# A change to a kernel

A Trainium2 kernel in raw Bass for eight cores. Each change is traced through the code before it is run; then its result is given, and at the end why.

## The inputs

From the reference program:

~~~python
kernel_name = 'mk_seq_postln_d1_jaxref_r8_890d24'
_drawn_inputs = setup_inputs
def setup_inputs(seed: int=0):
    np.random.seed(seed)
    _w = jnp.asarray
    def _L0_attn_setup():
        import jax, jax.numpy as jnp
        import numpy as np
        B, S, HID = (2, 256, 256)
        NH, D_NOPE, D_ROPE, D_Q, D_V, LORA = (16, 128, 64, 192, 128, 64)
        SCALE = D_Q ** (-0.5)
        EPS = 1e-06
        def _rms_norm(x, weight, eps=EPS):
            xf = x.astype(jnp.float32)
            var = jnp.mean(xf * xf, axis=-1, keepdims=True)
            return (weight * (xf * jax.lax.rsqrt(var + eps))).astype(x.dtype)
        def _rotate_half(x):
            half = x.shape[-1] // 2
            return jnp.concatenate([-x[..., half:], x[..., :half]], axis=-1)
        key = jax.random.key(seed)
        ks = jax.random.split(key, 5)
        return {'hidden_states': jax.random.normal(ks[0], (B, S, HID), dtype=jnp.float32), 'Wq': jax.random.normal(ks[1], (NH * D_Q, HID), dtype=jnp.float32) * 0.02, 'Wkva': jax.random.normal(ks[2], (LORA + D_ROPE, HID), dtype=jnp.float32) * 0.02, 'kv_a_norm_weight': jnp.ones((LORA,), dtype=jnp.float32), 'Wkvb': jax.random.normal(ks[3], (NH * (D_NOPE + D_V), LORA), dtype=jnp.float32) * 0.02, 'Wo': jax.random.normal(ks[4], (HID, NH * D_V), dtype=jnp.float32) * 0.02, 'cos': jnp.ones((1, D_ROPE), dtype=jnp.float32), 'sin': jnp.zeros((1, D_ROPE), dtype=jnp.float32)}
    _L0_attn_in = _L0_attn_setup()
    def _L0_ffn_setup():
        import jax, jax.numpy as jnp
        import numpy as np
        DIM_IN = 256
        DIM_HIDDEN = 1024
        key = jax.random.key(seed)
        k_x, k_g, k_u, k_d = jax.random.split(key, 4)
        s_in = 1.0 / np.sqrt(DIM_IN)
        s_hid = 1.0 / np.sqrt(DIM_HIDDEN)
        x = jax.random.normal(k_x, (4, 256, DIM_IN), dtype=jnp.float32)
        w_gate = jax.random.uniform(k_g, (DIM_HIDDEN, DIM_IN), jnp.float32, -s_in, s_in)
        w_up = jax.random.uniform(k_u, (DIM_HIDDEN, DIM_IN), jnp.float32, -s_in, s_in)
        w_down = jax.random.uniform(k_d, (DIM_IN, DIM_HIDDEN), jnp.float32, -s_hid, s_hid)
        return {'x': x, 'w_gate': w_gate, 'w_up': w_up, 'w_down': w_down}
    _L0_ffn_in = _L0_ffn_setup()
    _d = {'L0_attn_hidden_states': _L0_attn_in['hidden_states'], 'L0_attn_Wq': _L0_attn_in['Wq'], 'L0_attn_Wkva': _L0_attn_in['Wkva'], 'L0_attn_kv_a_norm_weight': _L0_attn_in['kv_a_norm_weight'], 'L0_attn_Wkvb': _L0_attn_in['Wkvb'], 'L0_attn_Wo': _L0_attn_in['Wo'], 'L0_attn_cos': _L0_attn_in['cos'], 'L0_attn_sin': _L0_attn_in['sin'], 'L0_ffn_w_gate': _L0_ffn_in['w_gate'], 'L0_ffn_w_up': _L0_ffn_in['w_up'], 'L0_ffn_w_down': _L0_ffn_in['w_down']}
    _x0 = _d['L0_attn_hidden_states']
    _d['L0_attn_hidden_states'] = jax.random.normal(jax.random.fold_in(jax.random.key(seed), 1), (8, 256, 256), dtype=_x0.dtype)
    del _x0
    return _d
def setup_inputs(seed=0):
    import zlib
    import numpy as np
    out = dict(_drawn_inputs(seed))
    spreads = {'L0_attn_kv_a_norm_weight': (1.0, 0.6),
     'L0_attn_cos': (1.0, 0.6),
     'L0_attn_sin': (0.0, 0.8)}
    factors = {'L0_attn_Wq': 8.0}
    for name, (base, spread) in spreads.items():
        noise = np.random.default_rng([zlib.crc32(name.encode()), seed]).standard_normal(out[name].shape)
        drawn = base * np.exp(spread * noise) if base else spread * noise
        out[name] = jnp.asarray(drawn.astype(out[name].dtype))
    for name, factor in factors.items():
        out[name] = (out[name] * factor).astype(out[name].dtype)
    return out
~~~

## The kernel

This version passes the check below. Parts that the changes do not touch are left out, as marked.

~~~python
from contextlib import ExitStack
import numpy as np
import concourse.bass as bass
from concourse import mybir
from concourse.alu_op_type import AluOpType as ALU
F32 = mybir.dt.float32
F32R = mybir.dt.float32r
ACT = mybir.ActivationFunctionType
N_CORES = 8
P = 128
S, HID = 256, 256
NH, NOPE, ROPE, DV, LORA = 16, 128, 64, 128, 64
DQ = NOPE + ROPE
FF = 1024
NT = S // P
NC = HID // P
NP = NH // 2
NJ = FF // P
NL = 4
ND = 2
WF = 2 * 2 * NC * P
A_SLOTS, B_SLOTS, F_SLOTS = 4, 3, 3
PROJECTED = {NP - 2: [0], NP - 1: [1, 2, 3]}
SPLIT_IN = [[], [0], [1], [2], [3], [4], [], []]
FIRST_POOL = 5
TURNED = 4
BY_TOKENS = 4
SCALE = float(DQ) ** -0.5
RMS_EPS = 1e-6
LN_EPS = 1e-5
MASKED = -3.0e38
TOP = 3.4e38
CAUSAL = 3 * P
WA_K, WA_PE, WA = 2 * HID, 2 * HID + 2 * LORA, 2 * HID + 2 * LORA + NC * 2 * ROPE
HALF = ROPE // 2
AT_SIN, AT_NORM, LINE = ROPE, 2 * ROPE, 2 * ROPE + LORA
ROW_SAME, ROW_SWAP, ROW = LORA, LORA + ROPE, LORA + 2 * ROPE
XW = NC * (S + P)
WB_O, WB = 2 * LORA, 2 * LORA + 2 * HID
def layer(nc, xw_in, x_in, line_in, wa, wb, wff, out):
    with ExitStack() as ctx:
        def sb(name, shape, dt=F32):
            return ctx.enter_context(nc.sbuf_tensor(name, shape, dt))
        def pb(name, shape):
            return ctx.enter_context(nc.psum_tensor(name, shape, F32))
        def sem(name):
            return ctx.enter_context(nc.semaphore(name))
        warm = sb("warm", [P, S], F32R)
        ident = sb("ident", [P, P])
# ... lines 50 to 62 left out
        b_hi, b_lo = (sb(f"b_{n}", [P, NP, HID], F32R) for n in ("hi", "lo"))
# ... lines 64 to 67 left out
        xt_hi, xt_lo = (sb(f"xt_{n}", [P, NC, S], F32R) for n in ("hi", "lo"))
        ckv = sb("ckv", [P, NT, P])
        squares = sb("squares", [P, NT, LORA])
        ssq, msq, rms = (sb(n, [P, NT]) for n in ("ssq", "msq", "rms"))
        kt = sb("kt", [P, P])
        kt_hi, kt_lo = (sb(f"kt_{n}", [P, S], F32R) for n in ("hi", "lo"))
        at = sb("at", [P, HID])
        q0 = sb("q0", [P, 2, 2, P])
        q1_hi, q1_lo = (sb(f"q1_{n}", [P, 2, 2, P], F32R) for n in ("hi", "lo"))
        prob = sb("prob", [P, 2, 2, CAUSAL])
        nmax, rowsum, rrow = (sb(n, [P, 2, 2, NT]) for n in ("nmax", "rowsum", "rrow"))
        pt = sb("pt", [P, 2, CAUSAL])
        o_hi, o_lo = (sb(f"o_{n}", [P, NP, S], F32R) for n in ("hi", "lo"))
        x_tok = sb("x_tok", [P, NT, HID])
        stats = sb("stats", [P, NT, 6])
        moments = sb("moments", [P, NT, 2])
        vareps, rstd = sb("vareps", [P, NT]), sb("rstd", [P, NT])
        x1, y = sb("x1", [P, NT, HID]), sb("y", [P, NT, HID])
# ... lines 86 to 91 left out
        s_ps = [pb(f"s_ps{h}", [P, 512]) for h in range(2)]
        t_ps = [pb(f"t_ps{h}", [P, 512]) for h in range(2)]
        o_ps = pb("o_ps", [P, 2, S])
        o_bank = o_ps[:, :, :].rearrange("p h s -> p (h s)")
        early_q_ps = o_ps
        a_ps = pb("a_ps", [P, 512])
        b_ps = pb("b_ps", [P, 512])
# ... lines 99 to 120 left out
        b_done, b_hi_ready, b_lo_ready = sem("b_done"), sem("b_hi_ready"), sem("b_lo_ready")
        at_done, at_ready = sem("at_done"), sem("at_ready")
        q_done, q_act_ready, q_lo_ready = sem("q_done"), sem("q_act_ready"), sem("q_lo_ready")
        s_done, max_ready, exp_ready, rrow_ready, prob_ready, t_done, pt_ready = (
            [sem(f"{n}{h}") for h in range(2)] for n in (
                "s_done", "max_ready", "exp_ready", "rrow_ready", "prob_ready", "t_done", "pt_ready"))
        o_done, o_hi_ready, o_lo_ready = (sem(n) for n in ("o_done", "o_hi_ready", "o_lo_ready"))
# ... lines 128 to 139 left out
        def a_fold(to, s):
            return to[:, :, 2 * s:2 * s + 2, 0:LORA]
        def a_rope(to, s):
            return to[:, :, 2 * s:2 * s + 2, LORA:P]
        def q_bank(s):
            return early_q_ps if s == 1 else q_ps
        def o_of_ps(s):
            return (s_ps[0] if s == NP - 2 else o_bank)[:, 0:S]
        def fold_bank(s):
            return s_ps[0] if s == 1 else a_ps
        def fold_of_ps(s):
            return fold_bank(s)[:, 0:NC * P].rearrange("p (c h l) -> p c h l", c=NC, h=2)
        def rope_of_raw(s):
            return wa_raw[:, s % A_SLOTS, WA_PE:WA].rearrange("p (c h d) -> p c h d", c=NC, h=2)
        def gu_of(parts, g, c, j):
            at = ((j % 2 * 2 + g) * NC + c) * P
            return parts[:, j // 2, at:at + P]
        def four_of(parts, g, c):
            return parts[:, 0:BY_TOKENS // 2, :].rearrange("p i (j g c f) -> p g c i j f", j=2, g=2, c=NC)[:, g, c, :, :, :]
        def unit(j):
            return j - BY_TOKENS + NT
        def chunk_of(parts, n):
            return parts[:, n // 2, n % 2 * (WF // 2):(n % 2 + 1) * (WF // 2)]
        def raw_of(n):
            return ff_raw[:, n // 2 % F_SLOTS, n % 2 * (WF // 2):(n % 2 + 1) * (WF // 2)]
        def dn_of(parts, j):
            return parts[:, NL + j // 4, j % 4 * HID:(j % 4 + 1) * HID]
        block = ctx.enter_context(nc.Block())
        @block.sync
        def _(sp):
            def load_a(s):
                if s >= A_SLOTS:
                    sp.wait_ge(a_done, s - A_SLOTS + 1)
                    sp.wait_ge(pe_lo_ready, s - A_SLOTS + 1)
                sp.dma_start(wa_raw[:, s % A_SLOTS, :], wa[s]).then_inc(wa_loaded[s], 16)
            def load_b(s):
                if s >= B_SLOTS:
                    sp.wait_ge(b_done, s - B_SLOTS + 1)
                sp.dma_start(wb_raw[:, s % B_SLOTS, :], wb[s]).then_inc(wb_loaded[s], 16)
            def load_f(i):
                if i >= F_SLOTS:
                    sp.wait_ge(gu_lo_ready, min(2 * (i - F_SLOTS + 1), FIRST_POOL))
                if i == F_SLOTS + 2:
                    sp.wait_ge(late_lo_ready, 1)
                sp.dma_start(ff_raw[:, i % F_SLOTS, :], wff[i]).then_inc(ff_loaded[i], 16)
            load_a(0)
            sp.dma_start(xw[:, :], xw_in).then_inc(xw_loaded, 16)
            for s in range(1, A_SLOTS):
                load_a(s)
            load_b(0)
            load_b(1)
            load_a(4)
            load_f(0)
            load_a(5)
            load_b(2)
            load_a(6)
            load_f(1)
            load_b(3)
            load_a(7)
            load_b(4)
            load_f(2)
# ... lines 201 to 212 left out
        def _(pe):
            def three(ps, w_hi, w_lo, m_hi, m_lo, start, stop):
                nc.tensor.matmul(ps, w_hi, m_hi, start=start, stop=False)
                nc.tensor.matmul(ps, w_hi, m_lo, start=False, stop=False)
                return nc.tensor.matmul(ps, w_lo, m_hi, start=False, stop=stop)
            def keep_busy(n, ps):
                for _ in range(n):
                    nc.tensor.matmul(ps[:, 0:S], warm[:, 0:P], warm[:, :], start=True, stop=True)
            def fold_a(s):
                pe.wait_ge(wa_loaded[s], 16)
                if s >= 2:
                    pe.wait_ge(a_lo_ready, 1 if s == 2 else s)
                for c in range(NC):
                    for h in range(2):
                        at = (c * 2 + h) * LORA
                        last = nc.tensor.matmul(fold_bank(s)[:, at:at + LORA],
                                                wa_raw[:, s % A_SLOTS, h * HID + c * P:h * HID + (c + 1) * P],
                                                wa_raw[:, s % A_SLOTS, WA_K + h * LORA:WA_K + (h + 1) * LORA],
                                                start=True, stop=True)
                last.then_inc(a_done, 1)
            def fold_turned(s):
                pe.wait_ge(wa_loaded[s], 16)
                for h in range(2):
                    last = nc.tensor.matmul(b_ps[h * LORA:(h + 1) * LORA, HID:2 * HID],
                                            wa_raw[:, s % A_SLOTS, WA_K + h * LORA:WA_K + (h + 1) * LORA],
                                            wa_raw[:, s % A_SLOTS, h * HID:(h + 1) * HID], start=True, stop=True)
                last.then_inc(at_done, 1)
            def turn_fold(s):
                pe.wait_ge(at_ready, s - TURNED + 1)
                pe.wait_ge(a_lo_ready, s)
                for c in range(NC):
                    last = nc.tensor.transpose(a_ps[:, c * P:(c + 1) * P], at[:, c * P:(c + 1) * P], ident[:, :])
                last.then_inc(a_done, 1)
            def queries(s):
                if s >= 2:
                    pe.wait_ge(q_lo_ready, 1 if s == 2 else s)
                pe.wait_ge(a_lo_ready, s + 1)
                pe.wait_ge(pe_lo_ready, s + 1)
                for h in range(2):
                    n = 2 * s + h
                    for c in range(NC):
                        if n == 0:
                            pe.wait_ge(xt_lo_ready[c], 1)
                        last = three(q_bank(s)[:, h, :], a_hi[:, c, n, :], a_lo[:, c, n, :], xt_hi[:, c, :], xt_lo[:, c, :],
                                     c == 0, c == NC - 1)
                last.then_inc(q_done, 1)
            def scores(s):
                pe.wait_ge(q_lo_ready, s + 1)
                i = s % 2
                for h in range(2):
                    if s >= 1:
                        pe.wait_ge(max_ready[h], s)
                    nc.tensor.matmul(s_ps[h][:, 0:P], q0[:, i, h, :], kt[:, :], start=True, stop=True)
                    last = three(s_ps[h][:, P:CAUSAL], q1_hi[:, i, h, :], q1_lo[:, i, h, :], kt_hi[:, :], kt_lo[:, :],
                                 True, True)
                    last.then_inc(s_done[h], 1)
            def transposes(s):
                for h in range(2):
                    if s >= 1:
                        pe.wait_ge(pt_ready[h], s)
                    pe.wait_ge(prob_ready[h], s + 1)
                    for i in range(3):
                        last = nc.tensor.transpose(t_ps[h][:, i * P:(i + 1) * P],
                                                   prob[:, s % 2, h, i * P:(i + 1) * P], ident[:, :])
                    last.then_inc(t_done[h], 1)
            def values(s):
                for h in range(2):
                    pe.wait_ge(pt_ready[h], s + 1)
                if s == NP - 2:
                    pe.wait_ge(max_ready[0], NP)
                elif s >= 1:
                    pe.wait_ge(o_lo_ready, min(s, NP - 2))
                for k in range(NT):
                    cols = slice(0, S) if k == 0 else slice(S, CAUSAL)
                    for h in range(2):
                        last = nc.tensor.matmul(o_of_ps(s)[h * LORA:(h + 1) * LORA, k * P:S], ckv[:, k, 0:LORA],
                                                pt[:, h, cols], start=(k == 0), stop=(k == NT - 1))
                last.then_inc(o_done, 1)
            def fold_b(s):
                pe.wait_ge(wb_loaded[s], 16)
                if s >= 1:
                    pe.wait_ge(b_lo_ready, s)
                for h in range(2):
                    last = nc.tensor.matmul(b_ps[h * LORA:(h + 1) * LORA, 0:HID],
                                            wb_raw[:, s % B_SLOTS, h * LORA:(h + 1) * LORA],
                                            wb_raw[:, s % B_SLOTS, WB_O + h * HID:WB_O + (h + 1) * HID],
                                            start=True, stop=True)
                last.then_inc(b_done, 1)
            def project(pairs, tiles=range(NT)):
                for s in pairs:
                    pe.wait_ge(o_lo_ready, s + 1)
                    pe.wait_ge(b_lo_ready, s + 1)
                    if s == 0:
                        pe.wait_ge(out_seeded, tiles[0] + 1)
                    for t in tiles:
                        cols = slice(t * P, (t + 1) * P)
                        last = three(out_ps[t][:, 0:HID], o_hi[:, s, cols], o_lo[:, s, cols], b_hi[:, s, :],
                                     b_lo[:, s, :], False, s == NP - 1)
                        if s == NP - 1:
                            last.then_inc(out_done, 1)
            def open_sums(ps):
                for t in range(NT):
                    last = nc.tensor.matmul(ps[t][:, 0:HID], warm[:, 0:P], warm[:, :], start=True, stop=False)
                return last
# ... lines 317 to 351 left out
            last.then_inc(kt_done, 1)
            queries(1)
            pe.wait_ge(kt_lo_ready, 1)
            scores(0)
            queries(2)
            fold_a(3)
            scores(1)
            fold_b(0)
            fold_turned(TURNED)
            for s in range(NP):
                transposes(s)
                if s + TURNED < NP:
                    turn_fold(s + TURNED)
                if s == NP - 3:
                    pe.wait_ge(q_lo_ready, NP)
                    open_sums(out_ps).then_inc(out_opened, 1)
                if s + 2 < NP:
                    scores(s + 2)
                if s + 3 < NP:
                    queries(s + 3)
                if s + 1 < NP:
                    fold_b(s + 1)
                if s + TURNED + 1 < NP:
                    fold_turned(s + TURNED + 1)
                project(PROJECTED.get(s, []), [0])
                values(s)
            project(range(4, NP), [0])
            project(range(NP - 1), [1])
            def turn(t):
                pe.wait_ge(x1_ready, t + 1)
                for c in range(NC):
                    last = nc.tensor.transpose(x1t_ps[t][:, c * P:(c + 1) * P], x1[:, t, c * P:(c + 1) * P],
                                               ident[:, :])
                last.then_inc(x1t_done, 1)
            def of_tokens(t, g):
                return slice(t * P, (t + 1) * P), tok_ps[t][g][:, 0:BY_TOKENS * P]
            def by_tokens_hi(t, g, between=None):
                if g == 0:
                    pe.wait_ge(gu_lo_ready, BY_TOKENS)
                    pe.wait_ge(x1t_hi_ready, t + 1)
                tok, ps = of_tokens(t, g)
                for c in range(NC):
                    nc.tensor.matmul(ps, x1t_hi[:, c, tok], four_of(ff_hi, g, c), start=(c == 0), stop=False)
                    if between is not None and c == NC - 1:
                        turn(between)
                    nc.tensor.matmul(ps, x1t_hi[:, c, tok], four_of(ff_lo, g, c), start=False, stop=False)
            def by_tokens_lo(t, g):
                if g == 0:
                    pe.wait_ge(x1t_lo_ready, t + 1)
                tok, ps = of_tokens(t, g)
                for c in range(NC):
                    last = nc.tensor.matmul(ps, x1t_lo[:, c, tok], four_of(ff_hi, g, c), start=False,
                                            stop=(c == NC - 1))
                if g == 1:
                    last.then_inc(gu_done, 1)
# ... lines 407 to 419 left out
            def turn_back():
                pe.wait_ge(h_ready, NT)
                for j in range(BY_TOKENS):
                    for t in range(NT):
                        at = j % 2 * S + t * P
                        last = nc.tensor.transpose(ht_ps[j // 2][:, at:at + P], h_tok[:, t, j * P:(j + 1) * P],
                                                   ident[:, :])
                    if j % 2:
                        last.then_inc(ht_done, 1)
# ... lines 429 to 448 left out
        def _(act):
            def copy(to, of):
                return nc.scalar.activation(to, of, ACT.Copy)
            def fold_hi(s):
                act.wait_ge(a_done, s + 1)
                copy(a_fold(a_hi, s), fold_of_ps(s)).then_inc(a_hi_ready, 1)
            def q_parts(s):
                act.wait_ge(q_done, s + 1)
                copy(q0[:, s % 2, :, :], q_bank(s)[:, :, 0:P])
                copy(q1_hi[:, s % 2, :, :], q_bank(s)[:, :, P:S]).then_inc(q_act_ready, 1)
            def exps(s, h):
                act.wait_ge(max_ready[h], s + 1)
                i = s % 2
                for t, cols in ((0, slice(0, P)), (1, slice(P, CAUSAL))):
                    last = nc.scalar.activation(prob[:, i, h, cols], prob[:, i, h, cols], ACT.Exp,
                                                bias=nmax[:, i, h, t:t + 1], scale=-1.0,
                                                accum_out=rowsum[:, i, h, t:t + 1])
                last.then_inc(exp_ready[h], 1)
            def pt_copy(s):
                act.wait_ge(t_done[0], s + 1)
                copy(pt[:, 0, :], t_ps[0][:, 0:CAUSAL]).then_inc(pt_ready[0], 1)
            def o_high(s):
                act.wait_ge(o_done, s + 1)
                copy(o_hi[:, s, :], o_of_ps(s)).then_inc(o_hi_ready, 1)
            def at_copy(s):
                act.wait_ge(at_done, s - TURNED + 1)
                copy(at[:, :], b_ps[:, HID:2 * HID]).then_inc(at_ready, 1)
            def b_high(s):
                act.wait_ge(b_done, s + 1)
                copy(b_hi[:, s, :], b_ps[:, 0:HID]).then_inc(b_hi_ready, 1)
            def out_seed(t):
                if t == 0:
                    act.wait_ge(x_loaded, 16)
                    act.wait_ge(out_opened, 1)
                copy(out_ps[t][:, 0:HID], x_tok[:, t, :]).then_inc(out_seeded, 1)
            def dn_seed(t):
                if t == 0:
                    act.wait_ge(dn_opened, 1)
                copy(dn_ps[t][:, 0:HID], x1[:, t, :]).then_inc(dn_seeded, 1)
            def gate_up_high(j):
                act.wait_ge(ff_loaded[j // 2], 16)
                copy(chunk_of(ff_hi, j), raw_of(j)).then_inc(gu_hi_ready, 1)
            act.dma_start(line[:, :], line_in).then_inc(line_loaded, 16)
            act.wait_ge(xw_loaded, 16)
            copy(xt_hi[:, 0, :], xt[:, 0, :]).then_inc(xt_hi_ready[0], 1)
            fold_hi(0)
            act.wait_ge(ckv_done, 1)
            for t in range(NT):
                last = nc.scalar.activation(squares[:, t, :], ckv_ps[:, t * P:t * P + LORA], ACT.Square,
# ... lines 498 to 503 left out
            fold_hi(2)
            act.wait_ge(kt_done, 1)
            copy(kt[:, :], kt_ps[:, 0:P])
            copy(kt_hi[:, :], kt_ps[:, 0:S]).then_inc(kt_hi_ready, 1)
            q_parts(1)
            for h in range(2):
                exps(0, h)
            q_parts(2)
            fold_hi(3)
            exps(1, 0)
            at_copy(TURNED)
            b_high(0)
            pt_copy(0)
            exps(1, 1)
            for s in range(NP):
                if s >= 1:
                    pt_copy(s)
                    o_high(s - 1)
                for j in SPLIT_IN[s]:
                    gate_up_high(j)
                if s == NP - 3:
                    for t in range(NT):
                        out_seed(t)
                if s + 2 < NP:
                    exps(s + 2, 0)
                if s == NP - 3:
                    b_high(s + 1)
                if s + 2 < NP:
                    exps(s + 2, 1)
                if s + 3 < NP:
                    q_parts(s + 3)
                if s + 4 < NP:
                    fold_hi(s + 4)
                if s + TURNED + 1 < NP:
                    at_copy(s + TURNED + 1)
                if s + 1 < NP and s != NP - 3:
                    b_high(s + 1)
            o_high(NP - 1)
            for t in range(NT):
                act.wait_ge(x1t_done, t + 1)
                copy(x1t_hi[:, :, t * P:(t + 1) * P], x1t_ps[t][:, 0:NC * P].rearrange("p (c s) -> p c s", c=NC))\
                    .then_inc(x1t_hi_ready, 1)
                act.wait_ge(x1_ready, t + 1)
                dn_seed(t)
            for t in range(NT):
                act.wait_ge(gu_done, t + 1)
                nc.scalar.activation(act_t[:, t, :], tok_ps[t][0][:, 0:BY_TOKENS * P], ACT.Tanh, scale=0.5)\
                    .then_inc(tanh_ready, 1)
            for j in range(BY_TOKENS, NJ + 1):
                if j < NJ:
                    act.wait_ge(gu_done, unit(j) + 1)
                    if j >= BY_TOKENS + 2:
                        act.wait_ge(h_ready, unit(j) - 1)
                    nc.scalar.activation(act_g[:, j % 2, :], gu_ps[j % len(gu_ps)][:, 0:S], ACT.Tanh, scale=0.5)\
                        .then_inc(tanh_ready, 1)
                if j - 1 >= BY_TOKENS:
                    act.wait_ge(h_ready, unit(j))
                    copy(h_hi[:, j - 1, :], h_sum[:, (j - 1) % 2, :]).then_inc(h_hi_ready, 1)
                if j == BY_TOKENS + 1:
                    for k in range(BY_TOKENS // 2):
                        act.wait_ge(ht_done, k + 1)
                        copy(h_hi[:, 2 * k:2 * k + 2, :], ht_ps[k][:, 0:2 * S]).then_inc(ht_hi_ready, 1)
        @block.vector
        def _(dve):
            tt, stt = nc.vector.tensor_tensor, nc.vector.scalar_tensor_tensor
            def low(to, of, high):
                return tt(to, of, high.bitcast(F32), ALU.subtract)
            def fold_lo(s):
                dve.wait_ge(a_hi_ready, s + 1)
                low(a_fold(a_lo, s), fold_of_ps(s), a_fold(a_hi, s)).then_inc(a_lo_ready, 1)
            def q_low(s):
                dve.wait_ge(q_act_ready, s + 1)
                low(q1_lo[:, s % 2, :, :], q_bank(s)[:, :, P:S], q1_hi[:, s % 2, :, :]).then_inc(q_lo_ready, 1)
            def maxima(s, h):
                dve.wait_ge(s_done[h], s + 1)
                if s == 0 and h == 0:
                    dve.wait_ge(mask_ready, 1)
                i = s % 2
                for t, cols in ((0, slice(0, P)), (1, slice(P, CAUSAL))):
                    last = nc.vector.tensor_tensor_reduce(
                        out=prob[:, i, h, cols], in0=s_ps[h][:, cols], in1=mask[:, (1 - t) * P:2 * P], scale=-SCALE,
                        scalar=TOP, op0=ALU.add, op1=ALU.min, accum_out=nmax[:, i, h, t:t + 1])
                last.then_inc(max_ready[h], 1)
            def row_reciprocals(s, h):
                dve.wait_ge(exp_ready[h], s + 1)
                nc.vector.reciprocal(rrow[:, s % 2, h, :], rowsum[:, s % 2, h, :]).then_inc(rrow_ready[h], 1)
            def pt_copy(s):
                dve.wait_ge(t_done[1], s + 1)
                nc.vector.tensor_copy(pt[:, 1, :], t_ps[1][:, 0:CAUSAL]).then_inc(pt_ready[1], 1)
            def o_low(s):
                dve.wait_ge(o_hi_ready, s + 1)
                low(o_lo[:, s, :], o_of_ps(s), o_hi[:, s, :]).then_inc(o_lo_ready, 1)
            def b_low(s):
                dve.wait_ge(b_hi_ready, s + 1)
                low(b_lo[:, s, :], b_ps[:, 0:HID], b_hi[:, s, :]).then_inc(b_lo_ready, 1)
            def gate_up_low(j):
                dve.wait_ge(gu_hi_ready, j + 1)
                low(chunk_of(ff_lo, j), raw_of(j), chunk_of(ff_hi, j)).then_inc(gu_lo_ready, 1)
            def moments_of(i, ps, done, t):
                dve.wait_ge(done, t + 1)
                nc.vector.bn_stats(stats[:, t, :], ps[t][:, 0:HID]).then_inc(stats_ready, 1)
                dve.wait_ge(stats_ready, i * NT + t + 1)
                nc.vector.bn_aggr(moments[:, t, :], stats[:, t, :]).then_inc(moments_ready, 1)
                dve.wait_ge(moments_ready, i * NT + t + 1)
                nc.vector.tensor_scalar(vareps[:, t:t + 1], moments[:, t, 1:2], LN_EPS, None, ALU.add)\
                    .then_inc(vareps_ready, 1)
            def scale_to(i, ps, t, to, ready):
                dve.wait_ge(rstd_ready, i * NT + t + 1)
                nc.vector.tensor_scalar(to[:, t, :], ps[t][:, 0:HID], moments[:, t, 0:1], rstd[:, t:t + 1],
                                        ALU.subtract, ALU.mult).then_inc(ready, 1)
            nc.vector.memset(warm[:, :].bitcast(F32), 0.0).then_inc(warm_ready, 1)
            nc.vector.memset(ones[:, :], 1.0)
            nc.vector.memset(row[:, :], 0.0).then_inc(row_products, 1)
            dve.wait_ge(line_loaded, 16)
            tt(cs_sq[:, :], line[:, 0:2 * ROPE], line[:, 0:2 * ROPE], ALU.mult).then_inc(row_products, 1)
# ... lines 619 to 629 left out
            dve.wait_ge(spread_done, 1)
            nc.vector.tensor_copy(spread[:, :], spread_ps[:, 0:ROW]).then_inc(spread_ready, 1)
            dve.wait_ge(xt_hi_ready[0], 1)
            low(xt_lo[:, 0, :], xt[:, 0, :], xt_hi[:, 0, :]).then_inc(xt_lo_ready[0], 1)
            fold_lo(0)
            dve.wait_ge(ssq_ready, 1)
            nc.vector.tensor_scalar(msq[:, :], ssq[:, :], 1.0 / LORA, RMS_EPS, ALU.mult, ALU.add).then_inc(msq_ready, 1)
            dve.wait_ge(ckv_ready, 1)
            dve.wait_ge(spread_ready, 1)
# ... lines 639 to 641 left out
            same = spread[:, ROW_SAME:ROW_SWAP].unsqueeze(1).broadcast_to([P, NT, ROPE])
            tt(ckv[:, :, LORA:P], k_raw[:, :, :], same, ALU.mult).then_inc(k_swapped, 1)
            dve.wait_ge(k_swapped, 1)
            tt(ckv[:, :, LORA:P], ckv[:, :, LORA:P], k_swap[:, :, :], ALU.add)
# ... lines 646 to 653 left out
            dve.wait_ge(kt_hi_ready, 1)
            low(kt_lo[:, :], kt_ps[:, 0:S], kt_hi[:, :]).then_inc(kt_lo_ready, 1)
            maxima(0, 0)
            q_low(1)
            maxima(0, 1)
            for h in range(2):
                row_reciprocals(0, h)
            q_low(2)
            fold_lo(3)
            for h in range(2):
                maxima(1, h)
            row_reciprocals(1, 0)
            pt_copy(0)
            b_low(0)
            for s in range(NP):
                if s >= 1:
                    pt_copy(s)
                if s >= NP - 3:
                    o_low(s - 1)
                if s + 2 < NP:
                    maxima(s + 2, 0)
                    if s == 0:
                        row_reciprocals(1, 1)
                    maxima(s + 2, 1)
                if 1 <= s < NP - 3:
                    o_low(s - 1)
                for j in SPLIT_IN[s]:
                    gate_up_low(j)
                if s + 2 < NP:
                    row_reciprocals(s + 2, 0)
                if s == NP - 3:
                    b_low(s + 1)
                if s + 2 < NP:
                    row_reciprocals(s + 2, 1)
                if s + 3 < NP:
                    q_low(s + 3)
                if s + 4 < NP:
                    fold_lo(s + 4)
                if s + 1 < NP and s != NP - 3:
                    b_low(s + 1)
            o_low(NP - 1)
            def x1t_low(t):
                cols = slice(t * P, (t + 1) * P)
                dve.wait_ge(x1t_hi_ready, t + 1)
                low(x1t_lo[:, :, cols], x1t_ps[t][:, 0:NC * P].rearrange("p (c s) -> p c s", c=NC), x1t_hi[:, :, cols])\
                    .then_inc(x1t_lo_ready, 1)
            moments_of(0, out_ps, out_done, 0)
# ... lines 701 to 705 left out
            def h_low(j):
                dve.wait_ge(h_hi_ready, j - BY_TOKENS + 1)
                low(h_lo[:, j, :], h_sum[:, j % 2, :], h_hi[:, j, :]).then_inc(h_lo_ready, 1)
            def ht_low(k):
                dve.wait_ge(ht_hi_ready, k + 1)
                low(h_lo[:, 2 * k:2 * k + 2, :], ht_ps[k][:, 0:2 * S], h_hi[:, 2 * k:2 * k + 2, :])\
                    .then_inc(ht_lo_ready, 1)
# ... lines 713 to 737 left out
        def _(pool):
            def keep(to, of):
                return nc.gpsimd.tensor_scalar(to, of, 1.0, 1.0, ALU.mult, ALU.mult)
            def low(to, of, high):
                return nc.gpsimd.tensor_tensor(to, of, high.bitcast(F32), ALU.subtract)
            def rope_parts(s):
                pool.wait_ge(wa_loaded[s], 16)
                keep(a_rope(a_hi, s), rope_of_raw(s)).then_inc(pe_hi_ready, 1)
                pool.wait_ge(pe_hi_ready, s + 1)
                low(a_rope(a_lo, s), rope_of_raw(s), a_rope(a_hi, s)).then_inc(pe_lo_ready, 1)
            def normalise(s, h):
                pool.wait_ge(rrow_ready[h], s + 1)
                i = s % 2
                for t, cols in ((0, slice(0, P)), (1, slice(P, CAUSAL))):
                    last = nc.gpsimd.tensor_scalar(prob[:, i, h, cols], prob[:, i, h, cols], rrow[:, i, h, t:t + 1],
                                                   1.0, ALU.mult, ALU.mult)
                last.then_inc(prob_ready[h], 1)
            def late_parts(j):
                pool.wait_ge(ff_loaded[j // 2], 16)
                keep(chunk_of(ff_hi, j), raw_of(j)).then_inc(late_hi_ready, 1)
                pool.wait_ge(late_hi_ready, j - FIRST_POOL + 1)
                low(chunk_of(ff_lo, j), raw_of(j), chunk_of(ff_hi, j)).then_inc(late_lo_ready, 1)
            def down_parts(n):
                pool.wait_ge(ff_loaded[NL + n // 2], 16)
                keep(chunk_of(ff_hi, NJ + n), raw_of(NJ + n)).then_inc(dn_hi_ready, 1)
                pool.wait_ge(dn_hi_ready, n + 1)
                low(chunk_of(ff_lo, NJ + n), raw_of(NJ + n), chunk_of(ff_hi, NJ + n)).then_inc(dn_lo_ready, 1)
            def inverse_roots(i):
                for t in range(NT):
                    pool.wait_ge(vareps_ready, i * NT + t + 1)
                    nc.gpsimd.tensor_tensor(rstd[:, t:t + 1], vareps[:, t:t + 1], mhalf[:, t:t + 1], ALU.pow)\
                        .then_inc(rstd_ready, 1)
            nc.gpsimd.memset(ident[:, :], 0.0).then_inc(zeroed, 1)
            pool.wait_ge(zeroed, 1)
            nc.gpsimd.affine_select(out=ident[:, :], in_=ident[:, :], compare_op=ALU.not_equal, fill=1.0, base=0,
# ... lines 773 to 781 left out
            pool.wait_ge(xt_hi_ready[1], 1)
            low(xt_lo[:, 1, :], xt[:, 1, :], xt_hi[:, 1, :]).then_inc(xt_lo_ready[1], 1)
            pool.wait_ge(msq_ready, 1)
            pool.wait_ge(mhalf_ready, 1)
            nc.gpsimd.tensor_tensor(rms[:, :], msq[:, :], mhalf[:, :], ALU.pow).then_inc(rms_ready, 1)
            rope_parts(1)
            rope_parts(2)
            rope_parts(3)
            for h in range(2):
                normalise(0, h)
            for s in range(NP):
                if s + 1 < NP:
                    for h in range(2):
                        normalise(s + 1, h)
                if s + 4 < NP:
                    rope_parts(s + 4)
            for j in range(FIRST_POOL, NJ - 1):
                late_parts(j)
            inverse_roots(0)
            late_parts(NJ - 1)
            for n in range(2 * ND):
                down_parts(n)
            inverse_roots(1)
def kernel(L0_attn_hidden_states, L0_attn_Wq, L0_attn_Wkva, L0_attn_kv_a_norm_weight, L0_attn_Wkvb, L0_attn_Wo,
# ... lines 806 to 808 left out
    def laid(a):
        return np.ascontiguousarray(a)
# ... lines 811 to 833 left out
    args = [nc.dram_tensor(name, a.shape, F32, kind="ExternalInput").ap() for name, a in cores[0].items()]
    out = nc.dram_tensor("out_dram", (S, HID), F32, kind="ExternalOutput").ap()
# ... lines 836 to 839 left out
~~~

## The check

Each version is built for the chip and then run in the instruction-level simulator with its race detector on. The run must end, and the outputs must be finite and agree with the reference within bounds. A version can fail by a data race, a semaphore race, a deadlock, NaN or inf, wrong values, a read of memory that it has not written, or a refusal by the build. The simulator fills memory that was never written with NaN and refuses most reads of bytes that still belong to an earlier tile.

## Change 1, to the kernel above

~~~diff
--- before.py
+++ after.py
@@ -20,8 +20,7 @@
 ND = 2
 WF = 2 * 2 * NC * P
 A_SLOTS, B_SLOTS, F_SLOTS = 4, 3, 3
-PROJECTED = {NP - 2: [0], NP - 1: [1, 2, 3]}
-SPLIT_IN = [[], [0], [1], [2], [3], [4], [], []]
+SPLIT_IN = {0: [0], 2: [1, 2], 4: [3, 4], 6: []}
 FIRST_POOL = 5
 TURNED = 4
 BY_TOKENS = 4
@@ -71,12 +70,12 @@
         ssq, msq, rms = (sb(n, [P, NT]) for n in ("ssq", "msq", "rms"))
         kt = sb("kt", [P, P])
         kt_hi, kt_lo = (sb(f"kt_{n}", [P, S], F32R) for n in ("hi", "lo"))
-        at = sb("at", [P, HID])
+        at = sb("at", [P, 2, HID])
         q0 = sb("q0", [P, 2, 2, P])
         q1_hi, q1_lo = (sb(f"q1_{n}", [P, 2, 2, P], F32R) for n in ("hi", "lo"))
         prob = sb("prob", [P, 2, 2, CAUSAL])
         nmax, rowsum, rrow = (sb(n, [P, 2, 2, NT]) for n in ("nmax", "rowsum", "rrow"))
-        pt = sb("pt", [P, 2, CAUSAL])
+        pt = sb("pt", [P, 2, 2, CAUSAL])
         o_hi, o_lo = (sb(f"o_{n}", [P, NP, S], F32R) for n in ("hi", "lo"))
         x_tok = sb("x_tok", [P, NT, HID])
         stats = sb("stats", [P, NT, 6])
@@ -143,12 +142,21 @@
             return to[:, :, 2 * s:2 * s + 2, LORA:P]
         def q_bank(s):
             return early_q_ps if s == 1 else q_ps
+        def half(s):
+            return slice(s % 2 * S, (s % 2 + 1) * S)
         def o_of_ps(s):
-            return (s_ps[0] if s == NP - 2 else o_bank)[:, 0:S]
+            return s_ps[0][:, 0:S] if s == NP - 2 else o_bank[:, half(s)]
+        def both(s):
+            return s + 1 if s >= NP - 2 else s + 2 - s % 2
+        def b_of_ps(s):
+            return b_ps[:, half(s + 1)]
+        def at_of_ps(s):
+            return s_ps[0][:, half(s)]
         def fold_bank(s):
             return s_ps[0] if s == 1 else a_ps
         def fold_of_ps(s):
-            return fold_bank(s)[:, 0:NC * P].rearrange("p (c h l) -> p c h l", c=NC, h=2)
+            cols = half(s) if s >= TURNED else slice(0, NC * P)
+            return fold_bank(s)[:, cols].rearrange("p (c h l) -> p c h l", c=NC, h=2)
         def rope_of_raw(s):
             return wa_raw[:, s % A_SLOTS, WA_PE:WA].rearrange("p (c h d) -> p c h d", c=NC, h=2)
         def gu_of(parts, g, c, j):
@@ -189,8 +197,8 @@
             load_b(0)
             load_b(1)
             load_a(4)
+            load_a(5)
             load_f(0)
-            load_a(5)
             load_b(2)
             load_a(6)
             load_f(1)
@@ -232,8 +240,9 @@
                 last.then_inc(a_done, 1)
             def fold_turned(s):
                 pe.wait_ge(wa_loaded[s], 16)
+                pe.wait_ge(max_ready[0], 2 if s < TURNED + 2 else 4)
                 for h in range(2):
-                    last = nc.tensor.matmul(b_ps[h * LORA:(h + 1) * LORA, HID:2 * HID],
+                    last = nc.tensor.matmul(at_of_ps(s)[h * LORA:(h + 1) * LORA, :],
                                             wa_raw[:, s % A_SLOTS, WA_K + h * LORA:WA_K + (h + 1) * LORA],
                                             wa_raw[:, s % A_SLOTS, h * HID:(h + 1) * HID], start=True, stop=True)
                 last.then_inc(at_done, 1)
@@ -241,7 +250,8 @@
                 pe.wait_ge(at_ready, s - TURNED + 1)
                 pe.wait_ge(a_lo_ready, s)
                 for c in range(NC):
-                    last = nc.tensor.transpose(a_ps[:, c * P:(c + 1) * P], at[:, c * P:(c + 1) * P], ident[:, :])
+                    last = nc.tensor.transpose(a_ps[:, half(s)][:, c * P:(c + 1) * P],
+                                               at[:, s % 2, c * P:(c + 1) * P], ident[:, :])
                 last.then_inc(a_done, 1)
             def queries(s):
                 if s >= 2:
@@ -258,6 +268,8 @@
                 last.then_inc(q_done, 1)
             def scores(s):
                 pe.wait_ge(q_lo_ready, s + 1)
+                if s in (2, 4):
+                    pe.wait_ge(at_ready, s)
                 i = s % 2
                 for h in range(2):
                     if s >= 1:
@@ -280,20 +292,20 @@
                     pe.wait_ge(pt_ready[h], s + 1)
                 if s == NP - 2:
                     pe.wait_ge(max_ready[0], NP)
-                elif s >= 1:
-                    pe.wait_ge(o_lo_ready, min(s, NP - 2))
+                elif s >= 2:
+                    pe.wait_ge(o_lo_ready, min(s - s % 2, NP - 2))
                 for k in range(NT):
                     cols = slice(0, S) if k == 0 else slice(S, CAUSAL)
                     for h in range(2):
                         last = nc.tensor.matmul(o_of_ps(s)[h * LORA:(h + 1) * LORA, k * P:S], ckv[:, k, 0:LORA],
-                                                pt[:, h, cols], start=(k == 0), stop=(k == NT - 1))
+                                                pt[:, s % 2, h, cols], start=(k == 0), stop=(k == NT - 1))
                 last.then_inc(o_done, 1)
             def fold_b(s):
                 pe.wait_ge(wb_loaded[s], 16)
                 if s >= 1:
-                    pe.wait_ge(b_lo_ready, s)
+                    pe.wait_ge(b_lo_ready, s - (s + 1) % 2)
                 for h in range(2):
-                    last = nc.tensor.matmul(b_ps[h * LORA:(h + 1) * LORA, 0:HID],
+                    last = nc.tensor.matmul(b_of_ps(s)[h * LORA:(h + 1) * LORA, :],
                                             wb_raw[:, s % B_SLOTS, h * LORA:(h + 1) * LORA],
                                             wb_raw[:, s % B_SLOTS, WB_O + h * HID:WB_O + (h + 1) * HID],
                                             start=True, stop=True)
@@ -358,23 +370,37 @@
             scores(1)
             fold_b(0)
             fold_turned(TURNED)
-            for s in range(NP):
+            fold_turned(TURNED + 1)
+            for s in range(0, NP - 2, 2):
                 transposes(s)
-                if s + TURNED < NP:
-                    turn_fold(s + TURNED)
-                if s == NP - 3:
+                if s + 4 < NP:
+                    turn_fold(s + 4)
+                queries(s + 3)
+                scores(s + 2)
+                transposes(s + 1)
+                if s + 4 < NP:
+                    turn_fold(s + 5)
+                else:
                     pe.wait_ge(q_lo_ready, NP)
                     open_sums(out_ps).then_inc(out_opened, 1)
-                if s + 2 < NP:
-                    scores(s + 2)
-                if s + 3 < NP:
-                    queries(s + 3)
-                if s + 1 < NP:
-                    fold_b(s + 1)
-                if s + TURNED + 1 < NP:
-                    fold_turned(s + TURNED + 1)
-                project(PROJECTED.get(s, []), [0])
+                scores(s + 3)
+                if s + 4 < NP:
+                    queries(s + 4)
+                if s == 0:
+                    fold_turned(TURNED + 2)
+                    fold_turned(TURNED + 3)
+                fold_b(s + 1)
+                fold_b(s + 2)
                 values(s)
+                values(s + 1)
+            transposes(NP - 2)
+            project([0, 1], [0])
+            transposes(NP - 1)
+            project([2], [0])
+            fold_b(NP - 1)
+            values(NP - 2)
+            values(NP - 1)
+            project([3], [0])
             project(range(4, NP), [0])
             project(range(NP - 1), [1])
             def turn(t):
@@ -466,16 +492,16 @@
                 last.then_inc(exp_ready[h], 1)
             def pt_copy(s):
                 act.wait_ge(t_done[0], s + 1)
-                copy(pt[:, 0, :], t_ps[0][:, 0:CAUSAL]).then_inc(pt_ready[0], 1)
+                copy(pt[:, s % 2, 0, :], t_ps[0][:, 0:CAUSAL]).then_inc(pt_ready[0], 1)
             def o_high(s):
-                act.wait_ge(o_done, s + 1)
+                act.wait_ge(o_done, both(s))
                 copy(o_hi[:, s, :], o_of_ps(s)).then_inc(o_hi_ready, 1)
             def at_copy(s):
-                act.wait_ge(at_done, s - TURNED + 1)
-                copy(at[:, :], b_ps[:, HID:2 * HID]).then_inc(at_ready, 1)
+                act.wait_ge(at_done, 2 if s < TURNED + 2 else 4)
+                copy(at[:, s % 2, :], at_of_ps(s)).then_inc(at_ready, 1)
             def b_high(s):
-                act.wait_ge(b_done, s + 1)
-                copy(b_hi[:, s, :], b_ps[:, 0:HID]).then_inc(b_hi_ready, 1)
+                act.wait_ge(b_done, min(s + 1 + s % 2, NP))
+                copy(b_hi[:, s, :], b_of_ps(s)).then_inc(b_hi_ready, 1)
             def out_seed(t):
                 if t == 0:
                     act.wait_ge(x_loaded, 16)
@@ -511,33 +537,46 @@
             q_parts(2)
             fold_hi(3)
             exps(1, 0)
-            at_copy(TURNED)
             b_high(0)
+            for s in (TURNED, TURNED + 1):
+                at_copy(s)
             pt_copy(0)
+            fold_hi(TURNED)
             exps(1, 1)
-            for s in range(NP):
-                if s >= 1:
+            for s in range(0, NP, 2):
+                if s >= 2:
                     pt_copy(s)
+                    if s + 4 < NP:
+                        fold_hi(s + 4)
+                    o_high(s - 2)
                     o_high(s - 1)
-                for j in SPLIT_IN[s]:
+                if s + 3 < NP:
+                    q_parts(s + 3)
+                for j in SPLIT_IN[s][:1]:
                     gate_up_high(j)
-                if s == NP - 3:
+                pt_copy(s + 1)
+                if s + 2 < NP:
+                    exps(s + 2, 0)
+                if s + 4 < NP:
+                    fold_hi(s + 5)
+                if s + 2 < NP:
+                    exps(s + 2, 1)
+                    for h in range(2):
+                        exps(s + 3, h)
+                for j in SPLIT_IN[s][1:]:
+                    gate_up_high(j)
+                if s + 4 < NP:
+                    q_parts(s + 4)
+                elif s + 2 < NP:
                     for t in range(NT):
                         out_seed(t)
+                if s == 0:
+                    for n in (TURNED + 2, TURNED + 3):
+                        at_copy(n)
+                b_high(s + 1)
                 if s + 2 < NP:
-                    exps(s + 2, 0)
-                if s == NP - 3:
-                    b_high(s + 1)
-                if s + 2 < NP:
-                    exps(s + 2, 1)
-                if s + 3 < NP:
-                    q_parts(s + 3)
-                if s + 4 < NP:
-                    fold_hi(s + 4)
-                if s + TURNED + 1 < NP:
-                    at_copy(s + TURNED + 1)
-                if s + 1 < NP and s != NP - 3:
-                    b_high(s + 1)
+                    b_high(s + 2)
+            o_high(NP - 2)
             o_high(NP - 1)
             for t in range(NT):
                 act.wait_ge(x1t_done, t + 1)
@@ -589,13 +628,13 @@
                 nc.vector.reciprocal(rrow[:, s % 2, h, :], rowsum[:, s % 2, h, :]).then_inc(rrow_ready[h], 1)
             def pt_copy(s):
                 dve.wait_ge(t_done[1], s + 1)
-                nc.vector.tensor_copy(pt[:, 1, :], t_ps[1][:, 0:CAUSAL]).then_inc(pt_ready[1], 1)
+                nc.vector.tensor_copy(pt[:, s % 2, 1, :], t_ps[1][:, 0:CAUSAL]).then_inc(pt_ready[1], 1)
             def o_low(s):
-                dve.wait_ge(o_hi_ready, s + 1)
+                dve.wait_ge(o_hi_ready, both(s))
                 low(o_lo[:, s, :], o_of_ps(s), o_hi[:, s, :]).then_inc(o_lo_ready, 1)
             def b_low(s):
-                dve.wait_ge(b_hi_ready, s + 1)
-                low(b_lo[:, s, :], b_ps[:, 0:HID], b_hi[:, s, :]).then_inc(b_lo_ready, 1)
+                dve.wait_ge(b_hi_ready, min(s + 1 + s % 2, NP))
+                low(b_lo[:, s, :], b_of_ps(s), b_hi[:, s, :]).then_inc(b_lo_ready, 1)
             def gate_up_low(j):
                 dve.wait_ge(gu_hi_ready, j + 1)
                 low(chunk_of(ff_lo, j), raw_of(j), chunk_of(ff_hi, j)).then_inc(gu_lo_ready, 1)
@@ -663,34 +702,43 @@
             for h in range(2):
                 maxima(1, h)
             row_reciprocals(1, 0)
+            b_low(0)
             pt_copy(0)
-            b_low(0)
-            for s in range(NP):
-                if s >= 1:
+            fold_lo(TURNED)
+            for s in range(0, NP, 2):
+                if s >= 2:
                     pt_copy(s)
-                if s >= NP - 3:
+                    if s + 4 < NP:
+                        fold_lo(s + 4)
+                    b_low(s - 1)
+                    b_low(s)
+                    o_low(s - 2)
                     o_low(s - 1)
-                if s + 2 < NP:
-                    maxima(s + 2, 0)
-                    if s == 0:
-                        row_reciprocals(1, 1)
-                    maxima(s + 2, 1)
-                if 1 <= s < NP - 3:
-                    o_low(s - 1)
-                for j in SPLIT_IN[s]:
+                if s + 3 < NP:
+                    q_low(s + 3)
+                if s == 0:
+                    row_reciprocals(1, 1)
+                for j in SPLIT_IN[s][:1]:
                     gate_up_low(j)
                 if s + 2 < NP:
+                    for h in range(2):
+                        maxima(s + 2, h)
+                pt_copy(s + 1)
+                if s + 4 < NP:
+                    fold_lo(s + 5)
+                if s + 2 < NP:
+                    maxima(s + 3, 0)
                     row_reciprocals(s + 2, 0)
-                if s == NP - 3:
-                    b_low(s + 1)
-                if s + 2 < NP:
+                    maxima(s + 3, 1)
                     row_reciprocals(s + 2, 1)
-                if s + 3 < NP:
-                    q_low(s + 3)
+                    for h in range(2):
+                        row_reciprocals(s + 3, h)
+                for j in SPLIT_IN[s][1:]:
+                    gate_up_low(j)
                 if s + 4 < NP:
-                    fold_lo(s + 4)
-                if s + 1 < NP and s != NP - 3:
-                    b_low(s + 1)
+                    q_low(s + 4)
+            b_low(NP - 1)
+            o_low(NP - 2)
             o_low(NP - 1)
             def x1t_low(t):
                 cols = slice(t * P, (t + 1) * P)
@@ -789,12 +837,14 @@
             rope_parts(3)
             for h in range(2):
                 normalise(0, h)
-            for s in range(NP):
-                if s + 1 < NP:
+            for h in range(2):
+                normalise(1, h)
+            for s in range(0, NP - 2, 2):
+                for n in (s + 2, s + 3):
+                    if n + 2 < NP:
+                        rope_parts(n + 2)
                     for h in range(2):
-                        normalise(s + 1, h)
-                if s + 4 < NP:
-                    rope_parts(s + 4)
+                        normalise(n, h)
             for j in range(FIRST_POOL, NJ - 1):
                 late_parts(j)
             inverse_roots(0)
~~~

### Trace

1. The diff, hunk by hunk.
- `SPLIT_IN` becomes a dict keyed 0, 2, 4, 6; `PROJECTED` goes.
- `at` gains two slots (+1024 bytes per partition), and `pt` gains two (+3072).
- `half(s)` picks columns 0:256 or 256:512. It is used for `o_bank`, for `b_ps` (by s+1), for `a_ps` from s=4, and for the turned folds, which move from `b_ps` to `s_ps[0]`.
- SP: `load_a(5)` goes before `load_f(0)`.
- PE: `fold_turned` waits on `max_ready[0]`, `scores(2)` and `scores(4)` wait on `at_ready`, the `o_lo_ready` and `b_lo_ready` waits are paired, and the loop runs two heads-pairs at a time.
- ACT, DVE and Pool: the same two-step loops, with paired thresholds on `o_done`, `at_done`, `b_done`, `o_hi_ready` and `b_hi_ready`.

2. `s_ps[0]` as the turned bank. `fold_turned(4)` and `(5)` wait `max_ready[0]` ≥ 2, so `maxima(1,0)` has read the scores. `at_copy(4)` and `(5)` wait `at_done` ≥ 2, hence both PE writes are complete. Could `scores(2)` overwrite them? `if s in (2, 4): pe.wait_ge(at_ready, s)` needs both copies. For 6 and 7 the fold waits `max_ready[0]` ≥ 4, the copies wait `at_done` ≥ 4, and `scores(4)` waits `at_ready` ≥ 4. No two engines share the bank.

3. `at` slots. `at_copy(6)` overwrites slot 0, read by `turn_fold(4)`. It waits for `fold_turned(7)`, which follows both earlier turn_folds on PE; the Trainium skill's TensorE page states that matmuls start and complete in program order. Closed.

4. `a_ps` halves. `turn_fold(5)` writes half 1 while `fold_hi(4)`/`fold_lo(4)` use half 0 of the same bank. `pe.wait_ge(a_lo_ready, s)` requires 5, so `fold_lo(4)` is done. `turn_fold(6)` needs 6 and `turn_fold(7)` needs 7. Each fold is consumed before the next write.

5. `b_ps` pairs. `fold_b(0)` writes half 1; `fold_b(1)` and `(2)` write halves 0 and 1, both after `b_lo_ready` ≥ 1. `b_high(1)` waits min(3,8)=3, so both are written; `b_low(1)` and `b_low(2)` wait `b_hi_ready` ≥ 3, so ACT has left the bank. `fold_b(3)` and `(4)` wait 3. The last: `fold_b(7)` waits 7, `b_high(7)` and `b_low(7)` wait 8. Bank overlap is excluded at every trip.

6. `o_bank` pairs. `values(0)` and `(1)` have no `o_lo_ready` wait, but the bank was `q_bank(1)`, and `scores(1)` already waited `q_lo_ready` ≥ 2. `o_high(0)` waits `both(0)`=2; `o_low(0)` waits `o_hi_ready` ≥ 2. `values(2)` and `(3)` wait 2, `values(4)` and `(5)` wait 4. `values(7)` waits min(6,6)=6 and uses half 1; `values(6)` uses `s_ps[0]` after `max_ready[0]` ≥ 8. `both(6)`=7 and `both(7)`=8. Does `start=True` of `values(1)` spoil `values(0)`? It clears bits, not data, and that group has already finished.

7. `pt` and `t_ps`. `pt_copy(2)` writes slot 0, read by `values(0)`; it waits on `transposes(2)`, issued after `values(1)`. `transposes(s)` keeps its wait `pt_ready[h]` ≥ s, so the `t_ps` reader is done.

8. `prob`, `nmax`, `rowsum`, `rrow`. `maxima(2,h)` overwrites slot 0 after `scores(2)`, which PE issues after `transposes(0)`, itself after `normalise(0)`. `scores(3)` follows `transposes(1)`. At s=2, `scores(4)` follows `transposes(2)` and `scores(5)` follows `transposes(3)`. The statistics of the same slot are consumed by that chain too.

9. `q0`, `q1`. `q_parts(3)` overwrites slot 1 after `queries(3)`, issued after `scores(1)`; `q_parts(4)` follows `queries(4)`, issued after `scores(3)`. `queries(4)` waits `q_lo_ready` ≥ 4, so `q_ps` is free.

10. Deadlock, first trip. PE: transposes(0), turn_fold(4), queries(3), scores(2), transposes(1), turn_fold(5), scores(3), queries(4), fold_turned(6,7), fold_b(1,2), values(0,1). ACT meets at_copy(4,5), pt_copy(0), fold_hi(4), exps(1,1), q_parts(3); each producer precedes in PE order. DVE reaches `row_reciprocals(1,1)` after `q_low(3)`, needing only `queries(3)`, ahead of `transposes(1)`, which needs `normalise(1)`. `fold_lo(5)` waits for ACT's `fold_hi(5)`, behind `exps(2,0)`, which needs `maxima(2,0)`, earlier on DVE. `maxima(3,0)` then needs `scores(3)`, which asks only `max_ready` ≥ 3 and `q_lo_ready` ≥ 4. No cycle.

11. Pool. rope_parts(4), normalise(2), rope_parts(5), normalise(3). `queries(4)` needs `pe_lo_ready` ≥ 5, available after `normalise(1)`. `queries(5)` needs 6, after `normalise(2)`, itself needed by the `transposes(2)` before it. The middle trip gives 6 and 7 likewise.

12. SP. `load_a(5)` waits `a_done` ≥ 2, from `fold_a(1)`. `load_a(7)` stands behind `load_b(3)`, which waits `b_done` ≥ 1, from `fold_b(0)`. `load_b(4)` waits 2. The later loads are left out. Even `load_f(5)` with `gu_lo_ready` ≥ 5 and `late_lo_ready` ≥ 1 depends only on work up to `scores(7)`, ahead of `fold_b(5)`, so a load behind it cannot close a cycle.

13. Last trips. At s=4, `open_sums` waits `q_lo_ready` ≥ 8; `queries(7)` precedes it, and ACT's `q_parts(7)` follows only `o_high(3)`. `out_seed` comes after `exps(7)`; `open_sums` precedes `scores(7)`. The tail projects 0,1 / 2 / 3 / 4..7 once each for tile 0. `fold_b(7)` waits on `b_low(6)`, which DVE reaches at s=6. ACT's `b_high(7)` follows `pt_copy(7)`, whose transposes precede `fold_b(7)`. `SPLIT_IN` splits 0, 1, 2, 3, 4 in order on both engines.

14. Space. Growth is 4096 bytes per partition. The `out_ps` alias and several SBUF allocations are left out, so the total cannot be formed; large visible arrays make it a residual risk.

15. No ordering fault was found. The riskiest access is `fold_turned` into `s_ps[0]`, closed by the `max_ready[0]` wait in front and `at_ready` in `scores`. The forecast is a pass, with a build refusal for space as the main remaining doubt.

Verdict before the run: it passes the check (chance of passing: 82 in 100).

### Result

The version passed the check. It also gave the right result on a Trainium2 chip.

## Why change 1 passed

A near version failed with a data race:

~~~text
PsumBankConflict: PSUM bank conflict (core 0): DVE READ(o_ps) and the earlier Activation READ(o_ps) both use PSUM bank 5, partitions 0-31, and nothing orders them: the earlier instruction is Activation instruction #53 and engine DVE is only synchronized with Activation instructions through #52.
Prior Instruction I-913 : ACT Activation wait:S[o_done]>=2 out=[dt.float32r@o_hi_set+256:[[2048, 128], [1, 256]]] in=[dt.float32@o_ps_set+256:[[512, 128], [1, 256]], 0, 1, 0] func=ActivationFunctionType.Copy  update:S[o_hi_ready]++1
[cut]
~~~

From that version to this one:

~~~diff
--- before.py
+++ after.py
@@ -146,5 +146,7 @@
             return slice(s % 2 * S, (s % 2 + 1) * S)
         def o_of_ps(s):
-            return o_bank[:, half(s)]
+            return s_ps[0][:, 0:S] if s == NP - 2 else o_bank[:, half(s)]
+        def both(s):
+            return s + 1 if s >= NP - 2 else s + 2 - s % 2
         def b_of_ps(s):
             return b_ps[:, half(s + 1)]
@@ -289,6 +291,8 @@
                 for h in range(2):
                     pe.wait_ge(pt_ready[h], s + 1)
-                if s >= 2:
-                    pe.wait_ge(o_lo_ready, s - s % 2)
+                if s == NP - 2:
+                    pe.wait_ge(max_ready[0], NP)
+                elif s >= 2:
+                    pe.wait_ge(o_lo_ready, min(s - s % 2, NP - 2))
                 for k in range(NT):
                     cols = slice(0, S) if k == 0 else slice(S, CAUSAL)
@@ -491,5 +495,5 @@
                 copy(pt[:, s % 2, 0, :], t_ps[0][:, 0:CAUSAL]).then_inc(pt_ready[0], 1)
             def o_high(s):
-                act.wait_ge(o_done, s + 1)
+                act.wait_ge(o_done, both(s))
                 copy(o_hi[:, s, :], o_of_ps(s)).then_inc(o_hi_ready, 1)
             def at_copy(s):
@@ -627,8 +631,8 @@
                 nc.vector.tensor_copy(pt[:, s % 2, 1, :], t_ps[1][:, 0:CAUSAL]).then_inc(pt_ready[1], 1)
             def o_low(s):
-                dve.wait_ge(o_hi_ready, s + 1)
+                dve.wait_ge(o_hi_ready, both(s))
                 low(o_lo[:, s, :], o_of_ps(s), o_hi[:, s, :]).then_inc(o_lo_ready, 1)
             def b_low(s):
-                dve.wait_ge(b_hi_ready, s + 1)
+                dve.wait_ge(b_hi_ready, min(s + 1 + s % 2, NP))
                 low(b_lo[:, s, :], b_of_ps(s), b_hi[:, s, :]).then_inc(b_lo_ready, 1)
             def gate_up_low(j):
~~~

The riskiest new sharing is `o_bank`: pairs s and s+1 now sit in its two halves, and ACT and DVE both read that bank. In the near version `o_low(s)` waited `o_hi_ready` ≥ s+1. Its message names an ACT copy that waits `o_done` ≥ 2, reads `o_ps` from column 256 and writes `o_hi` from 256. That is `o_high(1)`. The DVE read is not named, but it is ordered only up to the ACT instruction just before, which is `o_high(0)`; so it is `o_low(0)`, released by the first increment while ACT reads the other half. Disjoint columns do not help: the Trainium skill's PSUM page says two engines on one bank and quadrant collide, reads against reads included. The message applies the same rule.

Here `dve.wait_ge(o_hi_ready, both(s))` gives 2 for s=0 and s=1, so both ACT reads are over before DVE starts. `act.wait_ge(o_done, both(s))` likewise keeps ACT off until both values are written. At the end pair 6 uses `s_ps[0]`, so `both(6)`=7 suffices, and `both(7)`=8.

The starting kernel's s+1 wait was safe because for s = 1 to 5 `values(s)` waited `o_lo_ready` ≥ s, so `o_high(s)` could not start before `o_low(s-1)` had finished; pair 6 used `s_ps[0]`, and `values(7)` waited for `o_low(5)`.

`b_low` needed the same pairing, though the message does not report it: `b_high(3)` and `b_high(4)` both count before `b_low(3)` starts. For `b_low(1)` the order already held, since `fold_lo(6)` before it waits for `fold_hi(6)`, which ACT issues after `b_high(2)`.

The trace in hindsight. Step 6 decided it, with `both(0)`=2 for `o_low(0)`; step 5 did the same for `b_ps`.

Step 1, "`at` gains two slots": it gains one and then has two, as its +1024 bytes says; the same holds for `pt`.

Step 10, `q_low(3)` "needing only `queries(3)`": it waits `q_act_ready` ≥ 4, so also ACT's `q_parts(3)`, behind `exps(1,1)`. No cycle follows.

Step 13, "follows only `o_high(3)`": `q_parts(7)` also follows `pt_copy(4)` and `o_high(2)`; `transposes(4)` precedes `queries(7)`, so this is harmless.

Steps 12 and 14 rested partly on left-out loads and allocations; the pass settles the space doubt and shows no hang.

To carry over. When a change puts two results in halves of one PSUM bank that two engines read in turn, check that the second engine waits for the first engine's reads of both halves, or, where it waits half by half, that the second half is written only after the second engine has read the first, since disjoint columns and read against read still collide.
